# A change to a kernel

A Trainium2 kernel in raw Bass. Each change is traced through the code before it is run; then its result is given, and at the end why.

## The inputs

The reference program's inputs, by name, type and shape:

~~~text
x: float32 [8, 256, 256]
ctx_1024: float32 [8, 256, 256]
g_xattn: float32 [1]
g_ffn: float32 [1]
L0_xattn_Wq: float32 [256, 256]
L0_xattn_Wk: float32 [256, 256]
L0_xattn_Wv: float32 [256, 256]
L0_ffn_clip_x: float32 [1]
L0_ffn_clip_down: float32 [1]
L0_ffn_w_gate: float32 [704, 256]
L0_ffn_w_up: float32 [704, 256]
L0_ffn_w_down: float32 [256, 704]
~~~

## The kernel

This version passes the check below. Parts that the changes do not touch are left out, as marked.

~~~python
from contextlib import ExitStack
import concourse.bass as bass
from concourse import mybir
P = 128
F32 = mybir.dt.float32
BF16 = mybir.dt.bfloat16
I16 = mybir.dt.int16
ALU = mybir.AluOpType
ACT = mybir.ActivationFunctionType
AX = mybir.AxisListType
B, S, D, I = 8, 256, 256, 704
KT = D // P
QT = S // P
NT = B * QT
HALF = B * S // 2
CH = 512
FULL = I // P
REST = I - FULL * P
SLOTS = FULL + 1
STEPS = NT // 2
LAST = B - 1
HQ_BUFS = 3
QMAX = 127.0
LN_EPS = 1e-5
MASKED = -1e30
SCORE_SCALE = float(D) ** -0.5
WARM_AT_START = 10
WARM_BEFORE_MAX = 2
WARM_AT_BARRIER2 = 7
FIRST_SLOTS = 6
SECOND_ACT_SLOTS = 7
THIRD_ACT_SLOTS = 7
def gated_block(nc, x, xc_in, wq_in, wk_in, wvT_in, scalars_in, wgu_in, wd_in, out):
    assert S == 256 and D == 256 and REST == P // 2 and B == 8 and HALF == 2 * CH
    with ExitStack() as stack:
        def sb(name, shape, dt=F32):
            return stack.enter_context(nc.sbuf_tensor(name, shape, dt))
        def sem(name):
            return stack.enter_context(nc.semaphore(name))
        xs = sb("xs", [P, NT, D])
        shared = sb("shared", [P, (2 * FULL + 1) * HALF])
        XC = B * 2 * KT * S
        xc = shared[:, 0:XC].rearrange("p (b n t s) -> p b n t s", b=B, n=2, t=KT)
        wgu = shared[:, XC:XC + SLOTS * 2 * D].rearrange("p (s n d) -> p s n d", s=SLOTS, n=2)
        hid = shared[:].rearrange("p (s n) -> p s n", n=HALF)
        wq_sb = sb("wq_sb", [P, KT, D])
        wk_sb = sb("wk_sb", [P, KT, D])
        wvT = sb("wvT", [P, KT, D])
        wvT_g = sb("wvT_g", [P, KT, D])
        wd = sb("wd", [P, KT, SLOTS * P])
        scalars = sb("scalars", [P, 4])
        tanh_g = sb("tanh_g", [P, 2])
        exp_clip = sb("exp_clip", [P, 2])
        one_exp = sb("one_exp", [P, 2])
        sig_clip = sb("sig_clip", [P, 2])
        clip_scale = sb("clip_scale", [P, 2])
# ... lines 57 to 89 left out
        xmax_all = sb("xmax_all", [P, B - 2 + 2 * QT])
        wmax = sb("wmax", [P, SLOTS, 2])
        wscale = sb("wscale", [P, SLOTS, 2])
        winv = sb("winv", [P, SLOTS, 2])
        wgu_i16 = sb("wgu_i16", [P, 2, 2, D], I16)
        wgu_q = sb("wgu_q", [P, SLOTS, 2, D], BF16)
        wdmax = sb("wdmax", [P, KT])
        wdscale = sb("wdscale", [P, KT])
        wdinv = sb("wdinv", [P, KT])
        wd_i16 = sb("wd_i16", [P, KT, SLOTS * P], I16)
        wd_q = sb("wd_q", [P, KT, SLOTS * P], BF16)
        wguT = sb("wguT", [P, SLOTS, 2, KT, P], BF16)
        wdT = sb("wdT", [P, FULL, D], BF16)
        wdT_rest = sb("wdT_rest", [P, 2, D], BF16)
# ... lines 104 to 106 left out
        act_inv = sb("act_inv", [P, 2])
# ... lines 108 to 115 left out
        out_scale = sb("out_scale", [P, KT])
        hq_i16 = [ints[:, p * (2 * FULL + 1) * P:(p + 1) * (2 * FULL + 1) * P].rearrange("p (s n) -> p s n", n=P)
                  for p in range(HQ_BUFS)]
        hq = [sb(f"hq{p}", [P, 2 * FULL + 1, P], BF16) for p in range(HQ_BUFS)]
        ps = stack.enter_context(nc.psum_tensor("ps", [P, 8, CH], F32))
        U, V0, V1, SC, AT, X2, RB, WT = range(8)
        VB = (V0, V1, WT, V0, V1, WT, V0, V1)
        TB = (U, V0, V1, SC, X2, WT, AT, RB)
        TURN_ORDER = (5, 0, 1, 2, 4, 3, 6, 7)
        def bank(n):
            return ps[:, n, :]
        def bank2(n):
            return ps[:, n, :].rearrange("p (t d) -> p t d", t=2)
        def inverse2(b):
            return rstd2[:, b] if b < LAST - 1 else xfactor[:, B - 2 + QT * (b - B + 2):B - 2 + QT * (b - B + 3)]
        def xn2_rows(b):
            return xn2[:, QT * b:QT * (b + 1), :]
        def turned(b):
            return TURN_ORDER.index(b) + 1
        def ctxT(b):
            return xc[:, b, 0]
        def xT(b):
            return xc[:, b, 1]
        def query_bank(b, f):
            return bank(SC)[:, 0:S] if b == 0 and f == 1 else bank2(U)[:, f, :]
        x1T = xn2[:].rearrange("p t d -> p (t d)").rearrange("p (c t n) -> p c t n", c=STEPS, t=KT)
        X1T_BANKS = (6, 7, 0, 1, 2, 3, 4, 5)
        def down_half(c, t):
            if c in (0, STEPS - 1):
                return ps[:, 6 + t, 0:2 * P]
            return bank2(c - 1)[:, t, :]
# ... lines 147 to 213 left out
        x1_turned = sem("x1_turned")
        x1T_ready = sem("x1T_ready")
        col_max_done = sem("col_max_done")
        clip_diag_done = sem("clip_diag_done")
        max_spread = sem("max_spread")
        act_scale_done = sem("act_scale_done")
        act_inv_done = sem("act_inv_done")
        gu_scale_done = sem("gu_scale_done")
        xq_int_act = sem("xq_int_act")
# ... lines 223 to 232 left out
        out_scale_done = sem("out_scale_done")
        hq_int_act = sem("hq_int_act")
        hq_int_dve = sem("hq_int_dve")
        hq_int_pool = sem("hq_int_pool")
        hq_ready = sem("hq_ready")
        down_done = sem("down_done")
        res_done = sem("res_done")
        stored = sem("stored")
        X_GROUPS = ((0, 1), (1, 2), (2, 4), (4, 6), (6, 8))
        def x_group(b):
            return 0 if b == 0 else 1 if b == 1 else 1 + b // 2
        block = stack.enter_context(nc.Block())
        @block.sync
        def _(sp):
            def load_x(n):
                b0, b1 = X_GROUPS[n]
                sp.dma_start(xs[:, QT * b0:QT * b1, :], x[:, QT * b0:QT * b1, :]).then_inc(x_here[n], 16)
            def load_xc(b):
                sp.dma_start(xc[:, b], xc_in[b]).then_inc(xc_here[b - 2], 16)
            def load_wgu(n):
                sp.dma_start(wgu[:, 2 * n:2 * n + 2], wgu_in[:, 2 * n:2 * n + 2]).then_inc(wgu_here[n], 16)
            sp.dma_start(wk_sb[:], wk_in).then_inc(wk_here, 16)
            sp.dma_start(xT(0), xc_in[0, :, 1]).then_inc(xT_here[0], 16)
            sp.dma_start(ctxT(0), xc_in[0, :, 0]).then_inc(c_here[0], 16)
            load_x(1)
            sp.dma_start(xT(1), xc_in[1, :, 1]).then_inc(xT_here[1], 16)
            sp.dma_start(ctxT(1), xc_in[1, :, 0]).then_inc(c_here[1], 16)
            sp.wait_ge(wv_here, 16)
            load_x(2)
            load_xc(2)
            load_wgu(0)
            load_xc(3)
            load_wgu(1)
            load_x(3)
            load_xc(4)
            sp.dma_start(wd[:], wd_in).then_inc(wd_here, 16)
            load_xc(5)
            load_wgu(2)
            load_x(4)
            load_xc(6)
            load_xc(7)
            for c in range(STEPS - 1):
                sp.wait_ge(res_done, c + 1)
                sp.dma_start(out[:, c], x1T[:, c]).then_inc(stored, 16)
            for t in range(KT):
                sp.wait_ge(res_done, STEPS + t)
                sp.dma_start(out[:, STEPS - 1, t], x1T[:, STEPS - 1, t]).then_inc(stored, 16)
            sp.wait_ge(stored, 16 * (STEPS + 1))
        @block.gpsimd
        def _(pool):
            nc.gpsimd.memset(dense[:], 1.0).then_inc(dense_set, 1)
            nc.gpsimd.memset(ones[:], 1.0).then_inc(ones_set, 1)
            nc.gpsimd.memset(ident[:], 0.0).then_inc(zeroed, 1)
            nc.gpsimd.memset(causal[:], 0.0).then_inc(zeroed, 1)
            nc.gpsimd.memset(minus_half[:], -0.5).then_inc(consts, 1)
            pool.wait_ge(zeroed, 2)
            nc.gpsimd.affine_select(out=ident[:], in_=ident[:], compare_op=ALU.not_equal, fill=1.0, base=0,
                                    pattern=[[-1, P]], channel_multiplier=1).then_inc(consts, 1)
            nc.gpsimd.affine_select(out=causal[:, 0:P], in_=causal[:, 0:P], compare_op=ALU.is_ge, fill=MASKED, base=0,
                                    pattern=[[1, P]], channel_multiplier=-1).then_inc(consts, 1)
            pool.wait_ge(consts, 3)
            nc.gpsimd.tensor_copy(ident_bf[:], ident[:]).then_inc(consts, 1)
            nc.gpsimd.memset(wdT_rest[:], 0.0).then_inc(rest_zeroed, 1)
            nc.gpsimd.memset(xfactor[:], 1.0).then_inc(factors_set, 1)
            def inverse_deviation1(b):
                pool.wait_ge(mv1_done, b + 1)
                nc.gpsimd.tensor_scalar(var1[:, b], mv1[:, b, :, 1], LN_EPS, 1.0, ALU.add, ALU.mult).then_inc(
                    var1_done, 1)
                pool.wait_ge(var1_done, b + 1)
                nc.gpsimd.tensor_tensor(rstd1[:, b], var1[:, b], minus_half[:], ALU.pow).then_inc(rstd1_done, 1)
            def inverse_deviation2(b):
                pool.wait_ge(mv2_done, b + 1 if b < LAST else B + 1)
                nc.gpsimd.tensor_scalar(var2[:, b], mv2[:, b, :, 1], LN_EPS, 1.0, ALU.add, ALU.mult).then_inc(
                    var2_done, 1)
                pool.wait_ge(var2_done, b + 1)
                if b == LAST - 1:
                    pool.wait_ge(factors_set, 1)
                nc.gpsimd.tensor_tensor(inverse2(b), var2[:, b], minus_half[:], ALU.pow).then_inc(rstd2_done, 1)
            def apply2(b):
                nc.gpsimd.tensor_scalar(neg_mean[:, b], mv2[:, b, :, 0], -1.0, 1.0, ALU.mult, ALU.mult).then_inc(
                    neg_mean_done, 1)
                pool.wait_ge(neg_mean_done, b + 1)
                pool.wait_ge(rstd2_done, b + 1)
                for t in range(QT):
                    last = nc.gpsimd.tensor_scalar(xn2[:, QT * b + t, :], xs[:, QT * b + t, :], neg_mean[:, b, t:t + 1],
                                                   rstd2[:, b, t:t + 1], ALU.add, ALU.mult)
                last.then_inc(xn2_ready, 1)
            for b in range(3):
                inverse_deviation1(b)
            pool.wait_ge(tanh_done, 1)
            pool.wait_ge(wv_here, 16)
            nc.gpsimd.tensor_scalar(wvT_g[:].rearrange("p k d -> p (k d)"), wvT[:].rearrange("p k d -> p (k d)"),
                                    tanh_g[:, 0:1], 1.0, ALU.mult, ALU.mult).then_inc(wv_g_ready, 1)
            for b in range(B):
                if 1 <= b < LAST:
                    inverse_deviation2(b - 1)
                    apply2(b - 1)
                if b == LAST - 1:
                    pool.wait_ge(wdint_done, KT)
                    nc.gpsimd.tensor_copy(wd_q[:], wd_i16[:]).then_inc(wd_q_done, 1)
                if b + 3 < B:
                    inverse_deviation1(b + 3)
            for b in (LAST - 1, LAST):
                inverse_deviation2(b)
            for b in (LAST - 1, LAST):
                pool.wait_ge(rstd2_done, b + 1)
                pool.wait_ge(neg_dev_done, QT * (b - LAST + 2))
                for t in range(QT):
                    last = nc.gpsimd.tensor_scalar(xn2[:, QT * b + t, :], neg_dev[:, QT * (b - LAST + 1) + t, :],
                                                   inverse2(b)[:, t:t + 1], -1.0, ALU.mult, ALU.mult)
                last.then_inc(xn2_ready, 1)
            pool.wait_ge(act_inv_done, 1)
            pool.wait_ge(xn2T_ready, 2)
            nc.gpsimd.tensor_scalar(xq_i16[:, :, 2 * CH:3 * CH], xn2T[:], act_inv[:, 0:1], 1.0, ALU.mult,
                                    ALU.mult).then_inc(xq_int_pool, 1)
            pool.wait_ge(act_scale_done, 1)
            nc.gpsimd.tensor_scalar(gu_scale[:].rearrange("p s n -> p (s n)"), wscale[:].rearrange("p s n -> p (s n)"),
                                    act_scale[:, 0:1], 1.0, ALU.mult, ALU.mult).then_inc(gu_scale_done, 1)
            for i in range(FULL):
                pool.wait_ge(silu_done[1], i + 1)
                pool.wait_ge(up_out_done, i + 1)
                nc.gpsimd.tensor_tensor(hid[:, 2 * i + 1, :], up_sb[i % 2][:], silu1[i % 2][:],
                                        ALU.mult).then_inc(hid_done[1], 1)
            pool.wait_ge(act_scale_done, 2)
            nc.gpsimd.tensor_scalar(out_scale[:], wdscale[:], act_scale[:, 1:2], tanh_g[:, 1:2], ALU.mult,
                                    ALU.mult).then_inc(out_scale_done, 1)
            pool.wait_ge(act_inv_done, 2)
            for c in (2, 3):
                pool.wait_ge(hq_ready, c - 1)
                nc.gpsimd.tensor_scalar(hq_i16[c % HQ_BUFS][:, THIRD_ACT_SLOTS:, :],
                                        hid[:, THIRD_ACT_SLOTS:, c * P:(c + 1) * P], act_inv[:, 1:2], 1.0, ALU.mult,
                                        ALU.mult).then_inc(hq_int_pool, 1)
        @block.tensor
        def _(pe):
            def warm_up(products, bk):
                for _ in range(products):
                    nc.tensor.matmul(bank(bk), dense[:, 0:P], dense[:], start=True, stop=True)
            def keep_warm(products, bk):
                for _ in range(products):
                    nc.tensor.matmul(bank(bk)[:, 0:P], ones[:], ones[:], start=True, stop=True)
            def values_tile(b, k):
                weights = wvT_g if b == LAST else wvT
                for e in range(KT):
                    last = nc.tensor.matmul(bank2(VB[b])[:, k, :], ctxT(b)[:, e, k * P:(k + 1) * P], weights[:, e, :],
                                            start=(e == 0), stop=(e == KT - 1))
                return last
            def values(b):
                if b >= 2:
                    pe.wait_ge(xc_here[b - 2], 16)
                if b >= 3:
                    pe.wait_ge(vh_ready, b - 2)
                if b == LAST:
                    pe.wait_ge(wv_g_ready, 1)
                for k in range(QT):
                    last = values_tile(b, k)
                last.then_inc(v_done, 1)
            def project_queries(b):
                if b == 1:
                    pe.wait_ge(xT_here[b], 16)
                else:
                    pe.wait_ge(xc_here[b - 2], 16)
                for f in range(KT):
                    for e in range(KT):
                        last = nc.tensor.matmul(query_bank(b, f), a_sb[:, e, f * P:(f + 1) * P], xT(b)[:, e, :],
                                                start=(e == 0), stop=(e == KT - 1))
                    last.then_inc(u_done, 1)
            def spread_deviation(b):
                pe.wait_ge(rstd1_done, b + 1)
                if b >= 1:
                    pe.wait_ge(rbc_ready, b)
                for t in range(QT):
                    last = nc.tensor.transpose(bank(RB)[:, t * P:(t + 1) * P],
                                               rstd1[:, b, t:t + 1].to_broadcast([P, P]), ident[:])
                last.then_inc(rb_done, 1)
            def scores(b):
                pe.wait_ge(uT_ready, KT * (b + 1))
                for k, (c0, n) in enumerate(((0, S), (S, P))):
                    for f in range(KT):
                        last = nc.tensor.matmul(bank(SC)[:, c0:c0 + n], ctxT(b)[:, f, k * P:(k + 1) * P],
                                                uT[b % 2][:, f, k * P:S], start=(f == 0), stop=(f == KT - 1))
                last.then_inc(scores_done, 1)
            def attend(b):
                p = b % 2
                pe.wait_ge(exp_done, b + 1)
                pe.wait_ge(vh_ready, b + 1)
                if b >= 1:
                    pe.wait_ge(x1_done, b)
                nc.tensor.matmul(bank2(AT)[:, 0, :], probs0[p][:, 0:P], vh[p][:, 0, :], start=True, stop=True)
                nc.tensor.matmul(bank2(AT)[:, 1, :], probs0[p][:, P:S], vh[p][:, 0, :], start=True, stop=False)
                nc.tensor.matmul(bank2(AT)[:, 1, :], probs1[p][:], vh[p][:, 1, :], start=False,
                                 stop=True).then_inc(attn_done, 1)
            def transposes2(b):
                pe.wait_ge(xn2_ready, b + 1)
                for e in range(KT):
                    for t in range(QT):
                        last = nc.tensor.transpose(bank2(TB[b])[:, e, t * P:(t + 1) * P],
                                                   xn2[:, QT * b + t, e * P:(e + 1) * P], ident[:])
                last.then_inc(tr2_done, 1)
            def turn_gate_up(n, bk):
                pe.wait_ge(wgu_q_done, 2 * n + 2)
                view = ps[:, bk, :].bitcast(BF16).rearrange("p (s n k i) -> p s n k i", s=2, n=2, k=KT)
                for s in range(2):
                    for g in range(2):
                        for k in range(KT):
                            last = nc.tensor.transpose(view[:, s, g, k, :],
                                                       wgu_q[:, 2 * n + s, g, k * P:(k + 1) * P], ident_bf[:])
                last.then_inc(wgu_tr, 1)
            def turn_down(n, bk):
                pe.wait_ge(wd_q_done, 1)
                view = ps[:, bk, :].bitcast(BF16)[:, 0:3 * D].rearrange("p (s h) -> p s h", s=3)
                for s in range(3):
                    i0 = (3 * n + s) * P
                    for t in range(KT):
                        last = nc.tensor.transpose(view[:, s, t * P:(t + 1) * P], wd_q[:, t, i0:i0 + P], ident_bf[:])
                last.then_inc(wd_tr, 1)
            def spread_max(n, bk):
                pe.wait_ge(clip_diag_done, 2)
                pe.wait_ge(col_max_done, n + 1)
                nc.tensor.matmul(bank(bk)[:, 0:P], col_max[:, n:n + 1].to_broadcast([P, P]), clip_diag[:, n, :],
                                 start=True, stop=True).then_inc(max_spread, 1)
# ... lines 453 to 526 left out
            def gate_banks_read(half):
                return silu_done[half]
            def up_banks_read(half):
                return hid_done[0] if half == 0 else up_out_done
            def gate_input(half, c, k):
                if half == 0:
                    pe.wait_ge(xq_ready, KT * c + k + 1)
                elif k == 0:
                    pe.wait_ge(xq_ready, 2 * KT + c + 1)
            def hidden(i, half):
                for g, (read, done) in enumerate(((gate_banks_read(half), gate_done[half]),
                                                  (up_banks_read(half), up_done[half]))):
                    if i > 0:
# ... lines 540 to 555 left out
            for c in range(2):
                for g, done in enumerate((gate_done[0], up_done[0])):
                    for half in range(2):
                        rows = slice(half * REST, (half + 1) * REST)
                        for k in range(KT):
                            col = (2 * half + c) * CH
                            last = nc.tensor.matmul(ps[rows, 2 * g + c, :], wguT[:, FULL, g, k, rows],
                                                    xq[:, k, col:col + CH], start=(k == 0), stop=(k == KT - 1))
                    last.then_inc(done, 1)
# ... lines 565 to 567 left out
            def turn_x1(c):
                for t in range(KT):
                    for half in range(2):
                        last = nc.tensor.transpose(bank(X1T_BANKS[c])[:, (2 * t + half) * P:(2 * t + half + 1) * P],
                                                   xs[:, STEPS * half + c, t * P:(t + 1) * P], ident[:])
                last.then_inc(x1_turned, 1)
            pe.wait_ge(up_out_done, FULL)
# ... lines 575 to 577 left out
            turn_x1(2)
            turn_x1(3)
            pe.wait_ge(hid_done[0], FULL + 2)
            turn_x1(4)
            turn_x1(5)
            pe.wait_ge(wdT_ready, 4)
            turn_x1(6)
            turn_x1(7)
            pe.wait_ge(x1T_ready, 2)
            spread_max(1, 7)
            keep_warm(WARM_AT_BARRIER2, 6)
            def down_products(c, t, slots):
                cols = slice(t * P, (t + 1) * P)
                for i in slots:
                    if i < FULL:
                        nc.tensor.matmul(down_half(c, t), wdT[:, i, cols],
                                         hq[c % HQ_BUFS][:, 2 * i:2 * i + 2, :].rearrange("p h n -> p (h n)"),
                                         start=(i == 0), stop=False)
                    else:
                        for half in range(2):
                            last = nc.tensor.matmul(down_half(c, t)[:, half * P:(half + 1) * P],
                                                    wdT_rest[:, half, cols], hq[c % HQ_BUFS][:, 2 * FULL, :],
                                                    start=False, stop=(half == 1))
                        last.then_inc(down_done, 1)
            first = FIRST_SLOTS // 2
            for part, slots in enumerate((range(0, first), range(first, SLOTS))):
                pe.wait_ge(hq_ready, part + 1)
                for t in range(KT):
                    down_products(0, t, slots)
            for c in range(1, STEPS):
                pe.wait_ge(hq_ready, c + 2)
                if c < STEPS - 1:
                    pe.wait_ge(x1T_ready, c + 2)
                else:
                    pe.wait_ge(res_done, 1)
                for t in range(KT):
                    down_products(c, t, range(SLOTS))
        @block.scalar
        def _(act):
            act.dma_start(wq_sb[:], wq_in).then_inc(wq_here, 16)
            act.dma_start(xs[:, 0:QT, :], x[:, 0:QT, :]).then_inc(x_here[0], 16)
            act.dma_start(wvT[:], wvT_in).then_inc(wv_here, 16)
            act.dma_start(scalars[:], scalars_in).then_inc(scalars_here, 16)
            def deviation_out(b):
                act.wait_ge(rb_done, b + 1)
                nc.scalar.copy(r_bc[b % 2][:], bank(RB)[:, 0:S]).then_inc(rbc_ready, 1)
            def exponentials(b):
                p = b % 2
                act.wait_ge(max_done, b + 1)
                first = nc.scalar.activation(probs0[p][:], neg_scores[p][:, 0:S], ACT.Exp, bias=neg_max[:, b, 0:1], scale=-1.0,
                                     accum_out=row_sum[:, b, 0:1])
                if b == LAST:
                    first.then_inc(exp_done, 1)
                    act.wait_ge(max_done, b + 2)
                nc.scalar.activation(probs1[p][:], neg_scores[p][:, S:S + P], ACT.Exp, bias=neg_max[:, b, 1:2],
                                     scale=-1.0, accum_out=row_sum[:, b, 1:2]).then_inc(exp_done, 1)
            def values_out(b):
                act.wait_ge(v_done, b + 1)
                act.wait_ge(inv_sum_done, b + 1)
                for k in range(QT):
                    if b == LAST and k == 1:
                        act.wait_ge(inv_sum_done, b + 2)
                    last = nc.scalar.activation(vh[b % 2][:, k, :], bank2(VB[b])[:, k, :], ACT.Copy,
                                                scale=inv_sum[:, b, k:k + 1])
                    if b == LAST and k == 0:
                        last.then_inc(vh_ready, 1)
                last.then_inc(vh_ready, 1)
            def quantise_weights(s):
                p = s % 2
                act.wait_ge(winv_done, s // 2 + 1)
                for g in range(2):
                    last = nc.scalar.activation(wgu_i16[:, p, g, :], wgu[:, s, g, :], ACT.Copy,
                                                scale=winv[:, s, g:g + 1])
                last.then_inc(wint_done, 1)
                act.wait_ge(wint_done, s + 1)
                nc.scalar.copy(wgu_q[:, s].rearrange("p n d -> p (n d)"),
                               wgu_i16[:, p].rearrange("p n d -> p (n d)")).then_inc(wgu_q_done, 1)
            def quantise_down_weights(t):
                act.wait_ge(wdinv_done, 1)
                nc.scalar.activation(wd_i16[:, t, :], wd[:, t, :], ACT.Copy, scale=wdinv[:, t:t + 1]).then_inc(
                    wdint_done, 1)
            def wguT_out(n, bk):
                act.wait_ge(wgu_tr, n + 1)
                nc.scalar.copy(wguT[:, 2 * n:2 * n + 2].rearrange("p s n k i -> p (s n k i)"),
                               ps[:, bk, :].bitcast(BF16)).then_inc(wguT_ready, 1)
            def wdT_out():
                act.wait_ge(wd_tr, 1)
                nc.scalar.copy(wdT[:, 0:3, :].rearrange("p s h -> p (s h)"),
                               ps[:, 4, :].bitcast(BF16)[:, 0:3 * D]).then_inc(wdT_ready, 1)
                act.wait_ge(wd_tr, 2)
                nc.scalar.copy(wdT[:, 3:5, :].rearrange("p s h -> p (s h)"),
                               ps[:, 5, :].bitcast(BF16)[:, 0:2 * D]).then_inc(wdT_ready, 1)
                act.wait_ge(rest_zeroed, 1)
                for half in range(2):
                    rows = slice(half * REST, (half + 1) * REST)
                    nc.scalar.copy(wdT_rest[rows, half, :],
                                   ps[rows, 5, :].bitcast(BF16)[:, 2 * D:3 * D]).then_inc(wdT_ready, 1)
            def x1T_out(c):
                act.wait_ge(x1_turned, c + 1)
                nc.scalar.copy(x1T[:, c].rearrange("p t n -> p (t n)"), bank(X1T_BANKS[c])).then_inc(x1T_ready, 1)
            for e, bk in enumerate((X2, AT)):
                act.wait_ge(a_mm, e + 1)
# ... lines 680 to 685 left out
            for b in range(LAST - 1):
# ... lines 687 to 691 left out
                elif b <= 4:
                    quantise_weights(b + 1)
                else:
                    quantise_down_weights(0)
                if b == 1:
# ... lines 697 to 707 left out
            for t in range(QT):
                nc.scalar.activation(neg_dev[:, t, :], xs[:, NT - 2 * QT + t, :], ACT.Identity,
                                     bias=mv2[:, LAST - 1, t, 0:1], scale=-1.0).then_inc(neg_dev_done, 1)
            for t, bk in enumerate((RB, SC)):
                act.wait_ge(mv2_done, LAST + t + 1)
                nc.scalar.activation(neg_dev[:, QT + t, :], bank(bk)[:, 0:D], ACT.Identity, bias=mv2[:, LAST, t, 0:1],
                                     scale=-1.0).then_inc(neg_dev_done, 1)
            for t, bk in enumerate((RB, SC)):
                nc.scalar.copy(xs[:, NT - QT + t, :], bank(bk)[:, 0:D]).then_inc(x1_out, 1)
            for n, b in enumerate((4, 5)):
                act.wait_ge(tr2_done, turned(b))
                nc.scalar.copy(xn2T[:, :, n * S:(n + 1) * S], bank2(TB[b])).then_inc(xn2T_ready, 1)
            act.wait_ge(act_inv_done, 1)
            for b in (1, 3, 6, 7):
                act.wait_ge(tr2_done, turned(b))
                nc.scalar.activation(xq_i16[:, :, b * S:(b + 1) * S], bank2(TB[b]), ACT.Copy,
                                     scale=act_inv[:, 0:1]).then_inc(xq_int_act, 1)
            def silu_unit(i, half, p):
                act.wait_ge(gate_done[half], i + 1)
                if half == 0 and i > 0:
                    act.wait_ge(hid_done[0], i)
                if half == 1 and i > 1:
                    act.wait_ge(hid_done[1], i - 1)
                dst = silu0 if half == 0 else silu1[p]
                nc.scalar.activation(dst[:], ps[:, 4 * half:4 * half + 2, :].rearrange("p c n -> p (c n)"),
                                     ACT.Silu, scale=gu_scale[:, i, 0:1]).then_inc(silu_done[half], 1)
            def up_out(i, p):
                act.wait_ge(up_done[1], i + 1)
                nc.scalar.activation(up_sb[p][:], ps[:, 6:8, :].rearrange("p c n -> p (c n)"), ACT.Copy,
                                     scale=gu_scale[:, i, 1:2]).then_inc(up_out_done, 1)
            act.wait_ge(gu_scale_done, 1)
            act.wait_ge(silu_loaded, 1)
            for i in range(FULL):
                silu_unit(i, 0, i % 2)
                silu_unit(i, 1, i % 2)
                up_out(i, i % 2)
            act.wait_ge(hid_done[0], FULL)
            for c in range(2):
                act.wait_ge(gate_done[0], FULL + c + 1)
                nc.scalar.activation(silu0[:, c * CH:(c + 1) * CH], bank(c), ACT.Silu,
                                     scale=gu_scale[:, FULL, 0:1]).then_inc(silu_done[0], 1)
            wdT_out()
            for c in range(STEPS - 2):
                x1T_out(c)
            act.wait_ge(act_inv_done, 2)
            def hidden_ints(c, s0, s1):
                nc.scalar.activation(hq_i16[c % HQ_BUFS][:, s0:s1, :], hid[:, s0:s1, c * P:(c + 1) * P], ACT.Copy,
                                     scale=act_inv[:, 1:2]).then_inc(hq_int_act, 1)
            hidden_ints(0, 0, 3)
            hidden_ints(0, FIRST_SLOTS, FIRST_SLOTS + 3)
            hidden_ints(1, 0, SECOND_ACT_SLOTS)
            hidden_ints(2, 0, THIRD_ACT_SLOTS)
            for c in (STEPS - 2, STEPS - 1):
                x1T_out(c)
            for c in range(HQ_BUFS, STEPS):
                act.wait_ge(hq_ready, c - 1)
                hidden_ints(c, 0, THIRD_ACT_SLOTS if c == HQ_BUFS else 2 * FULL + 1)
        @block.vector
        def _(dve):
            def stats1(b):
                dve.wait_ge(x_here[x_group(b)], 16)
                for t in range(QT):
                    last = nc.vector.bn_stats(bn1[:, b, t, :], xs[:, QT * b + t, :])
                last.then_inc(bn1_done, 1)
            def variance1(b):
                dve.wait_ge(bn1_done, b + 1)
                for t in range(QT):
                    last = nc.vector.bn_aggr(mv1[:, b, t, :], bn1[:, b, t, :])
                last.then_inc(mv1_done, 1)
            def scale_queries(b, f):
                dve.wait_ge(u_done, KT * b + f + 1)
                dve.wait_ge(rbc_ready, b + 1)
                nc.vector.tensor_tensor(uT[b % 2][:, f, :], query_bank(b, f), r_bc[b % 2][:],
                                        ALU.mult).then_inc(uT_ready, 1)
            def scale_queries_whole(b):
                dve.wait_ge(u_done, KT * (b + 1))
                dve.wait_ge(rbc_ready, b + 1)
                nc.vector.tensor_tensor(uT[b % 2][:], bank2(U), r_bc[b % 2][:].unsqueeze(1).to_broadcast([P, KT, S]),
                                        ALU.mult).then_inc(uT_ready, KT)
            def row_max(b):
                dve.wait_ge(scores_done, b + 1)
                for k, (c0, n) in enumerate(((0, S), (S, P))):
                    last = nc.vector.tensor_tensor_reduce(neg_scores[b % 2][:, c0:c0 + n], bank(SC)[:, c0:c0 + n],
                                                          causal[:, 0:n], -1.0, -MASKED, ALU.add, ALU.min,
                                                          accum_out=neg_max[:, b, k:k + 1])
                    if b == LAST and k == 0:
                        last.then_inc(max_done, 1)
                last.then_inc(max_done, 1)
            def invert_sum(b):
                dve.wait_ge(exp_done, b + 1)
                nc.vector.reciprocal(inv_sum[:, b], row_sum[:, b]).then_inc(inv_sum_done, 1)
            def residual(b):
                dve.wait_ge(attn_done, b + 1)
                rows = xs[:, QT * b:QT * (b + 1), :].rearrange("p t d -> p (t d)")
                nc.vector.scalar_tensor_tensor(out=rows, in0=bank(AT), scalar=tanh_g[:, 0:1], in1=rows, op0=ALU.mult,
                                               op1=ALU.add).then_inc(x1_done, 1)
            def stats2(b):
                dve.wait_ge(x1_done, b + 1)
                for t in range(QT):
                    last = nc.vector.bn_stats(bn2[:, b, t, :], xs[:, QT * b + t, :])
                last.then_inc(bn2_done, 1)
            def variance2(b):
                dve.wait_ge(bn2_done, b + 1)
                for t in range(QT):
                    last = nc.vector.bn_aggr(mv2[:, b, t, :], bn2[:, b, t, :])
                last.then_inc(mv2_done, 1)
            def largest2(b):
                dve.wait_ge(xn2_ready, b + 1)
                nc.vector.tensor_reduce(xmax[:, b:b + 1], xn2_rows(b).rearrange("p t d -> p (t d)"), AX.X, ALU.max,
                                        apply_absolute_value=True).then_inc(xmax_done, 1)
            def weight_max(n):
                dve.wait_ge(wgu_here[n], 16)
                nc.vector.tensor_reduce(wmax[:, 2 * n:2 * n + 2, :].rearrange("p s n -> p (s n)"),
                                        wgu[:, 2 * n:2 * n + 2].rearrange("p s n d -> p (s n) d"), AX.X, ALU.max,
                                        apply_absolute_value=True).then_inc(wmax_done, 1)
            def weight_scale(n):
                dve.wait_ge(wmax_done, n + 1)
                nc.vector.tensor_scalar(wscale[:, 2 * n:2 * n + 2], wmax[:, 2 * n:2 * n + 2], 1.0 / QMAX, None,
                                        ALU.mult).then_inc(wscale_done, 1)
                dve.wait_ge(wscale_done, n + 1)
                nc.vector.reciprocal(winv[:, 2 * n:2 * n + 2], wscale[:, 2 * n:2 * n + 2]).then_inc(winv_done, 1)
# ... lines 829 to 836 left out
            def down_weight_max(t):
                if t == 0:
                    dve.wait_ge(wd_here, 16)
                nc.vector.tensor_reduce(wdmax[:, t:t + 1], wd[:, t, :], AX.X, ALU.max,
                                        apply_absolute_value=True).then_inc(wdmax_done, 1)
            def down_weight_scale():
                dve.wait_ge(wdmax_done, KT)
                nc.vector.tensor_scalar(wdscale[:], wdmax[:], 1.0 / QMAX, None, ALU.mult).then_inc(wdscale_done, KT)
                dve.wait_ge(wdscale_done, KT)
                nc.vector.reciprocal(wdinv[:], wdscale[:]).then_inc(wdinv_done, 1)
            def clip_scales():
                dve.wait_ge(exp_clip_done, 1)
                nc.vector.tensor_scalar(one_exp[:], exp_clip[:], 1.0, None, ALU.add).then_inc(clip_step, 1)
                dve.wait_ge(clip_step, 1)
                nc.vector.reciprocal(sig_clip[:], one_exp[:]).then_inc(clip_step, 1)
                dve.wait_ge(clip_step, 2)
                nc.vector.tensor_scalar(clip_scale[:], sig_clip[:], 1.0 / QMAX, None, ALU.mult).then_inc(clip_step, 1)
                dve.wait_ge(clip_step, 3)
                dve.wait_ge(consts, 2)
                for n in range(2):
                    nc.vector.tensor_scalar(clip_diag[:, n, :], ident[:], clip_scale[:, n:n + 1], None,
                                            ALU.mult).then_inc(clip_diag_done, 1)
            for b in range(2):
                stats1(b)
# ... lines 861 to 864 left out
            for b in range(LAST):
# ... lines 866 to 891 left out
                if b == LAST - 1:
                    dve.wait_ge(wgu_tr, 3)
                    nc.vector.tensor_copy(wguT[:, 4:6].rearrange("p s n k i -> p (s n k i)"),
                                          ps[:, X2, :].bitcast(BF16)).then_inc(wguT_last, 1)
                if b >= 2:
                    largest2(b - 2)
# ... lines 898 to 915 left out
            dve.wait_ge(rstd2_done, B)
            nc.vector.tensor_tensor_reduce(xmax_all[:], xmax[:], xfactor[:], 1.0, 0.0, ALU.mult, ALU.max,
                                           accum_out=col_max[:, 0:1]).then_inc(col_max_done, 1)
            def global_scale(n, bk):
                dve.wait_ge(max_spread, n + 1)
                nc.vector.tensor_reduce(act_scale[:, n:n + 1], bank(bk)[:, 0:P], AX.X, ALU.max).then_inc(
                    act_scale_done, 1)
                dve.wait_ge(act_scale_done, n + 1)
                nc.vector.reciprocal(act_inv[:, n:n + 1], act_scale[:, n:n + 1]).then_inc(act_inv_done, 1)
            global_scale(0, RB)
            def input_ints(b):
                dve.wait_ge(tr2_done, turned(b))
                nc.vector.tensor_scalar(xq_i16[:, :, b * S:(b + 1) * S], bank2(TB[b]), act_inv[:, 0:1], None,
                                        ALU.mult).then_inc(xq_int_dve, 1)
            def input_clip(k, c):
                cols = (slice(None), k, slice(c * CH, (c + 1) * CH))
                nc.vector.tensor_scalar(xq[cols], xq_i16[cols], QMAX, -QMAX - 1, ALU.min, ALU.max).then_inc(
                    xq_ready, 1)
            dve.wait_ge(act_inv_done, 1)
            for b in (0, 2):
                input_ints(b)
# ... lines 937 to 945 left out
            def product(i):
                dve.wait_ge(up_done[0], i + 1)
                dve.wait_ge(silu_done[0], i + 1)
                nc.vector.scalar_tensor_tensor(
                    out=hid[:, 2 * i, :], in0=ps[:, 2:4, :].rearrange("p c n -> p (c n)"),
                    scalar=gu_scale[:, i, 1:2], in1=silu0[:], op0=ALU.mult, op1=ALU.mult).then_inc(hid_done[0], 1)
            def largest_hidden(n, first, count):
                nc.vector.tensor_reduce(hmax[:, n:n + 1],
                                        hid[:, first:first + count, :].rearrange("p s n -> p (s n)"), AX.X, ALU.max,
                                        apply_absolute_value=True).then_inc(hmax_done, 1)
            dve.wait_ge(gu_scale_done, 1)
# ... lines 957 to 960 left out
                product(i)
                dve.wait_ge(hid_done[1], i)
                dve.wait_ge(hid_done[0], i + 1)
                largest_hidden(i, 2 * i - 1, 2)
            for c in range(2):
                cols = slice(c * CH, (c + 1) * CH)
                dve.wait_ge(up_done[0], FULL + c + 1)
                dve.wait_ge(silu_done[0], FULL + c + 1)
                nc.vector.scalar_tensor_tensor(out=hid[:, 2 * FULL, cols], in0=bank(2 + c),
                                               scalar=gu_scale[:, FULL, 1:2], in1=silu0[:, cols], op0=ALU.mult,
                                               op1=ALU.mult).then_inc(hid_done[0], 1)
            dve.wait_ge(hid_done[1], FULL)
            dve.wait_ge(hid_done[0], FULL + 2)
            largest_hidden(FULL, 2 * FULL - 1, 2)
            dve.wait_ge(hmax_done, FULL + 1)
            nc.vector.tensor_reduce(col_max[:, 1:2], hmax[:], AX.X, ALU.max).then_inc(col_max_done, 1)
            global_scale(1, 7)
            dve.wait_ge(act_inv_done, 2)
            def hidden_ints(c, s0, s1):
                nc.vector.tensor_scalar(hq_i16[c % HQ_BUFS][:, s0:s1, :], hid[:, s0:s1, c * P:(c + 1) * P],
                                        act_inv[:, 1:2], None, ALU.mult).then_inc(hq_int_dve, 1)
            def hidden_clip(c, s0, s1):
                nc.vector.tensor_scalar(hq[c % HQ_BUFS][:, s0:s1, :], hq_i16[c % HQ_BUFS][:, s0:s1, :], QMAX, -QMAX - 1,
                                        ALU.min, ALU.max).then_inc(hq_ready, 1)
            def finish(c, t):
                return nc.vector.scalar_tensor_tensor(out=x1T[:, c, t, :], in0=down_half(c, t),
                                                      scalar=out_scale[:, t:t + 1], in1=x1T[:, c, t, :], op0=ALU.mult,
                                                      op1=ALU.add)
            def finish_step(c):
                dve.wait_ge(down_done, KT * (c + 1))
                dve.wait_ge(x1T_ready, c + 1)
                for t in range(KT):
                    last = finish(c, t)
                last.then_inc(res_done, 1)
            hidden_ints(0, 3, FIRST_SLOTS)
            hidden_ints(0, FIRST_SLOTS + 3, 2 * FULL + 1)
            dve.wait_ge(hq_int_dve, 1)
            dve.wait_ge(hq_int_act, 1)
            hidden_clip(0, 0, FIRST_SLOTS)
            hidden_ints(1, SECOND_ACT_SLOTS, 2 * FULL + 1)
            dve.wait_ge(hq_int_dve, 2)
            dve.wait_ge(hq_int_act, 2)
            hidden_clip(0, FIRST_SLOTS, 2 * FULL + 1)
            dve.wait_ge(hq_int_dve, 3)
            dve.wait_ge(hq_int_act, 3)
            hidden_clip(1, 0, 2 * FULL + 1)
            dve.wait_ge(out_scale_done, 1)
            for c in range(2, STEPS):
                dve.wait_ge(hq_int_act, c + 2)
                if c <= HQ_BUFS:
                    dve.wait_ge(hq_int_pool, c - 1)
                if c >= HQ_BUFS:
                    dve.wait_ge(down_done, KT * (c - HQ_BUFS + 1))
                hidden_clip(c, 0, 2 * FULL + 1)
                finish_step(c - 2)
            finish_step(STEPS - 2)
            dve.wait_ge(x1T_ready, STEPS)
            for t in range(KT):
                dve.wait_ge(down_done, KT * (STEPS - 1) + t + 1)
                finish(STEPS - 1, t).then_inc(res_done, 1)
def kernel(**inputs):
    import numpy as np
    import concourse.bacc as bacc
    from concourse.bass_utils import run_bass_kernel_spmd
    given = {name: np.ascontiguousarray(value) for name, value in inputs.items()}
    def turned(a):
        return a.transpose(0, 2, 1).reshape(B, KT, P, S).transpose(0, 2, 1, 3)
    def by_rows(a):
        return a.reshape(KT, P, D).transpose(1, 0, 2)
    def slots(a):
        rest = a[FULL * P:I]
        return np.concatenate([a[0:FULL * P], rest, rest]).reshape(SLOTS, P, D).transpose(1, 0, 2)
    down = given["L0_ffn_w_down"].reshape(KT, P, I).transpose(1, 0, 2)
    scalars = np.concatenate([given[name].reshape(1) for name in
                              ("g_xattn", "g_ffn", "L0_ffn_clip_x", "L0_ffn_clip_down")])
    arrays = {
        "x": given["x"].reshape(NT, P, D).transpose(1, 0, 2),
        "xc": np.stack([turned(given["ctx_1024"]), turned(given["x"])], axis=2),
        "wq": by_rows(given["L0_xattn_Wq"]),
        "wk": by_rows(given["L0_xattn_Wk"]),
        "wvT": by_rows(given["L0_xattn_Wv"].T),
        "scalars": np.broadcast_to(scalars, (P, 4)),
        "wgu": np.stack([slots(given["L0_ffn_w_gate"]), slots(given["L0_ffn_w_up"])], axis=2),
        "wd": np.concatenate([down, down[:, :, FULL * P:I]], axis=2),
    }
    arrays = {f"in_{name}": np.ascontiguousarray(a) for name, a in arrays.items()}
    nc = bacc.Bacc("TRN2", target_bir_lowering=False, num_devices=1)
    args = [nc.dram_tensor(name, a.shape, mybir.dt.from_np(a.dtype), kind="ExternalInput").ap()
            for name, a in arrays.items()]
    out = nc.dram_tensor("out_0", (P, STEPS, 2, D), F32, kind="ExternalOutput").ap()
    gated_block(nc, *args, out)
    r = run_bass_kernel_spmd(nc, [arrays], core_ids=[0])
    packed = np.asarray(r.results[0]["out_0"])
    packed = packed.reshape(P, STEPS, KT, 2, P).transpose(3, 1, 4, 2, 0)
    return np.ascontiguousarray(packed).reshape(np.shape(inputs["x"]))
~~~

## The check

Each version is built for the chip and then run in the instruction-level simulator with its race detector on. The run must end, and the outputs must be finite and agree with the reference within bounds. A version can fail by a data race, a semaphore race, a deadlock, NaN or inf, wrong values, a read of memory that it has not written, or a refusal by the build. The simulator fills memory that was never written with NaN and refuses most reads of bytes that still belong to an earlier tile. The race detector takes semaphore waits and drains, with what follows from them, as order. Queue order serves between TensorE's matmuls and transposes, except in the row-tile case below; on another engine it does not order a compute instruction's write after an earlier compute instruction's read, whatever the distance. It also counts as data races, when nothing orders them, two engines on one PSUM bank and 32-partition quadrant, reads included; two matmuls from different row tiles of one tiling mode into one bank and quadrant; and two Pool instructions in which different Q7 cores both read or both write the same 16 partitions, the cores being counted from each operand's start partition. A wait on an engine's compute instruction covers its earlier compute instructions. Most reads of SBUF or PSUM bytes last written under another tensor's name are refused, padding included.

## Change 1, to the kernel above

~~~diff
--- before.py
+++ after.py
@@ -27,9 +27,8 @@
 WARM_AT_START = 10
 WARM_BEFORE_MAX = 2
 WARM_AT_BARRIER2 = 7
-FIRST_SLOTS = 6
 SECOND_ACT_SLOTS = 7
-THIRD_ACT_SLOTS = 7
+LATER_ACT_SLOTS = 8
 def gated_block(nc, x, xc_in, wq_in, wk_in, wvT_in, scalars_in, wgu_in, wd_in, out):
     assert S == 256 and D == 256 and REST == P // 2 and B == 8 and HALF == 2 * CH
     with ExitStack() as stack:
@@ -271,13 +270,13 @@
             load_x(4)
             load_xc(6)
             load_xc(7)
-            for c in range(STEPS - 1):
-                sp.wait_ge(res_done, c + 1)
-                sp.dma_start(out[:, c], x1T[:, c]).then_inc(stored, 16)
+            for n, (c0, c1) in enumerate(((0, 1), (1, 3), (3, 5), (5, 6), (6, 7))):
+                sp.wait_ge(res_done, n + 1)
+                sp.dma_start(out[:, c0:c1], x1T[:, c0:c1]).then_inc(stored, 16)
             for t in range(KT):
-                sp.wait_ge(res_done, STEPS + t)
+                sp.wait_ge(res_done, 6 + t)
                 sp.dma_start(out[:, STEPS - 1, t], x1T[:, STEPS - 1, t]).then_inc(stored, 16)
-            sp.wait_ge(stored, 16 * (STEPS + 1))
+            sp.wait_ge(stored, 16 * 7)
         @block.gpsimd
         def _(pool):
             nc.gpsimd.memset(dense[:], 1.0).then_inc(dense_set, 1)
@@ -353,15 +352,18 @@
                 pool.wait_ge(up_out_done, i + 1)
                 nc.gpsimd.tensor_tensor(hid[:, 2 * i + 1, :], up_sb[i % 2][:], silu1[i % 2][:],
                                         ALU.mult).then_inc(hid_done[1], 1)
+            def hidden_ints(c, s0):
+                nc.gpsimd.tensor_scalar(hq_i16[c % HQ_BUFS][:, s0:, :], hid[:, s0:, c * P:(c + 1) * P],
+                                        act_inv[:, 1:2], 1.0, ALU.mult, ALU.mult).then_inc(hq_int_pool, 1)
+            pool.wait_ge(act_inv_done, 2)
+            hidden_ints(1, SECOND_ACT_SLOTS)
             pool.wait_ge(act_scale_done, 2)
             nc.gpsimd.tensor_scalar(out_scale[:], wdscale[:], act_scale[:, 1:2], tanh_g[:, 1:2], ALU.mult,
                                     ALU.mult).then_inc(out_scale_done, 1)
-            pool.wait_ge(act_inv_done, 2)
-            for c in (2, 3):
-                pool.wait_ge(hq_ready, c - 1)
-                nc.gpsimd.tensor_scalar(hq_i16[c % HQ_BUFS][:, THIRD_ACT_SLOTS:, :],
-                                        hid[:, THIRD_ACT_SLOTS:, c * P:(c + 1) * P], act_inv[:, 1:2], 1.0, ALU.mult,
-                                        ALU.mult).then_inc(hq_int_pool, 1)
+            for c in range(2, STEPS):
+                if c >= HQ_BUFS:
+                    pool.wait_ge(hq_ready, c)
+                hidden_ints(c, LATER_ACT_SLOTS)
         @block.tensor
         def _(pe):
             def warm_up(products, bk):
@@ -599,13 +601,12 @@
                                                     wdT_rest[:, half, cols], hq[c % HQ_BUFS][:, 2 * FULL, :],
                                                     start=False, stop=(half == 1))
                         last.then_inc(down_done, 1)
-            first = FIRST_SLOTS // 2
-            for part, slots in enumerate((range(0, first), range(first, SLOTS))):
+            for part, slots in enumerate(((0, 1), (2, 3), (4, 5))):
                 pe.wait_ge(hq_ready, part + 1)
                 for t in range(KT):
                     down_products(0, t, slots)
             for c in range(1, STEPS):
-                pe.wait_ge(hq_ready, c + 2)
+                pe.wait_ge(hq_ready, c + 3)
                 if c < STEPS - 1:
                     pe.wait_ge(x1T_ready, c + 2)
                 else:
@@ -753,15 +754,15 @@
             def hidden_ints(c, s0, s1):
                 nc.scalar.activation(hq_i16[c % HQ_BUFS][:, s0:s1, :], hid[:, s0:s1, c * P:(c + 1) * P], ACT.Copy,
                                      scale=act_inv[:, 1:2]).then_inc(hq_int_act, 1)
-            hidden_ints(0, 0, 3)
-            hidden_ints(0, FIRST_SLOTS, FIRST_SLOTS + 3)
+            hidden_ints(0, 0, 2)
+            hidden_ints(0, 4, 8)
             hidden_ints(1, 0, SECOND_ACT_SLOTS)
-            hidden_ints(2, 0, THIRD_ACT_SLOTS)
-            for c in (STEPS - 2, STEPS - 1):
-                x1T_out(c)
-            for c in range(HQ_BUFS, STEPS):
-                act.wait_ge(hq_ready, c - 1)
-                hidden_ints(c, 0, THIRD_ACT_SLOTS if c == HQ_BUFS else 2 * FULL + 1)
+            for c in range(2, STEPS):
+                if c >= HQ_BUFS:
+                    act.wait_ge(hq_ready, c)
+                hidden_ints(c, 0, LATER_ACT_SLOTS)
+                if c in (4, 5):
+                    x1T_out(c + 2)
         @block.vector
         def _(dve):
             def stats1(b):
@@ -982,6 +983,12 @@
             def hidden_clip(c, s0, s1):
                 nc.vector.tensor_scalar(hq[c % HQ_BUFS][:, s0:s1, :], hq_i16[c % HQ_BUFS][:, s0:s1, :], QMAX, -QMAX - 1,
                                         ALU.min, ALU.max).then_inc(hq_ready, 1)
+            def clip_whole(c):
+                dve.wait_ge(hq_int_act, c + 2)
+                dve.wait_ge(hq_int_pool, c)
+                if c >= HQ_BUFS:
+                    dve.wait_ge(down_done, KT * (c - HQ_BUFS + 1))
+                hidden_clip(c, 0, 2 * FULL + 1)
             def finish(c, t):
                 return nc.vector.scalar_tensor_tensor(out=x1T[:, c, t, :], in0=down_half(c, t),
                                                       scalar=out_scale[:, t:t + 1], in1=x1T[:, c, t, :], op0=ALU.mult,
@@ -992,28 +999,38 @@
                 for t in range(KT):
                     last = finish(c, t)
                 last.then_inc(res_done, 1)
-            hidden_ints(0, 3, FIRST_SLOTS)
-            hidden_ints(0, FIRST_SLOTS + 3, 2 * FULL + 1)
+            def finish_pair(c, t):
+                dve.wait_ge(down_done, KT * (c + 2))
+                dve.wait_ge(x1T_ready, c + 2)
+                both = nc.vector.scalar_tensor_tensor(out=x1T[:, c:c + 2, t, :], in0=ps[:, c - 1:c + 1, t * S:(t + 1) * S],
+                                                      scalar=out_scale[:, t:t + 1], in1=x1T[:, c:c + 2, t, :],
+                                                      op0=ALU.mult, op1=ALU.add)
+                if t == KT - 1:
+                    both.then_inc(res_done, 1)
+            hidden_ints(0, 2, 4)
             dve.wait_ge(hq_int_dve, 1)
             dve.wait_ge(hq_int_act, 1)
-            hidden_clip(0, 0, FIRST_SLOTS)
-            hidden_ints(1, SECOND_ACT_SLOTS, 2 * FULL + 1)
+            hidden_clip(0, 0, 4)
+            hidden_ints(0, 8, 2 * FULL + 1)
+            dve.wait_ge(hq_int_act, 2)
+            hidden_clip(0, 4, 8)
             dve.wait_ge(hq_int_dve, 2)
-            dve.wait_ge(hq_int_act, 2)
-            hidden_clip(0, FIRST_SLOTS, 2 * FULL + 1)
-            dve.wait_ge(hq_int_dve, 3)
-            dve.wait_ge(hq_int_act, 3)
-            hidden_clip(1, 0, 2 * FULL + 1)
+            hidden_clip(0, 8, 2 * FULL + 1)
+            clip_whole(1)
+            clip_whole(2)
             dve.wait_ge(out_scale_done, 1)
-            for c in range(2, STEPS):
-                dve.wait_ge(hq_int_act, c + 2)
-                if c <= HQ_BUFS:
-                    dve.wait_ge(hq_int_pool, c - 1)
-                if c >= HQ_BUFS:
-                    dve.wait_ge(down_done, KT * (c - HQ_BUFS + 1))
-                hidden_clip(c, 0, 2 * FULL + 1)
-                finish_step(c - 2)
-            finish_step(STEPS - 2)
+            finish_step(0)
+            clip_whole(3)
+            clip_whole(4)
+            finish_pair(1, 0)
+            clip_whole(5)
+            finish_pair(1, 1)
+            clip_whole(6)
+            finish_pair(3, 0)
+            clip_whole(7)
+            finish_pair(3, 1)
+            finish_step(5)
+            finish_step(6)
             dve.wait_ge(x1T_ready, STEPS)
             for t in range(KT):
                 dve.wait_ge(down_done, KT * (STEPS - 1) + t + 1)
~~~

### Trace

1. The diff, hunk by hunk.
 - Constants: `FIRST_SLOTS` and `THIRD_ACT_SLOTS` go; `LATER_ACT_SLOTS = 8` arrives.
 - SP: seven stores, covering steps 0, 1-2, 3-4, 5, 6 and the two halves of 7, waiting on `res_done` 1..5 and then 6, 7; final `stored` wait 112.
 - Pool: converts hidden slots 7..10 for c=1 and 8..10 for c=2..7 (`hq_i16`, `hq_int_pool`); `out_scale` now comes after the first of them.
 - PE: step 0 runs in three parts; later steps wait `hq_ready` c+3.
 - Act: new slot ranges; `x1T_out(6)` and `x1T_out(7)` move behind `hidden_ints` of c=4 and c=5.
 - DVE: `clip_whole`, `finish_pair` over two PSUM banks, and a new order of clips and finishes.

2. Constants: FULL = 704//128 = 5, REST = 64, SLOTS = 6, 2*FULL+1 = 11 hidden slots, STEPS = 8, KT = 2. The removed names have no remaining use in the printed lines. Left-out lines are hidden and are not guessed at.

3. Does every slot of step 0 get its integers before its clip? Act writes 0..1 (`hq_int_act` 1) and 4..7 (2). DVE writes 2..3 (`hq_int_dve` 1) and 8..10 (2). `hidden_clip(0, 0, 4)` waits dve 1 and act 1; `hidden_clip(0, 4, 8)` waits act 2; `hidden_clip(0, 8, 2 * FULL + 1)` waits dve 2. All 11 slots are covered, and the same-engine reads have semaphore waits.

4. Step 1: Act writes 0..6 (act 3), Pool 7..10 (pool 1). `clip_whole(1)` waits `hq_int_act` 3 and `hq_int_pool` 1. Step 2: Act 0..7 (act 4), Pool 8..10 (pool 2); waits 4 and 2. Step 7: waits act 9 and pool 7; Act has made 2+7 = 9 increments and Pool 7. The counts fit, and each of these semaphores has a single incrementing engine.

5. `hq_ready` values: step 0 gives 1, 2, 3; step c gives c+3, ending at 10. PE part 0 uses i = 0, 1, hence hidden slots 0..3, after 1. Part 1 uses slots 4..7 after 2. Part 2 uses i = 4 (slots 8, 9) and i = 5 (slot 10) after 3. For c=1 PE waits 4, and for c=7 it waits 10. Each is the exact clip count.

6. Is `hq_i16` overwritten too early? For c=3 Act and Pool wait `hq_ready` 3, which is the last clip of step 0. For c=4 they wait 4, `clip_whole(1)`; for c=7 they wait 7, `clip_whole(4)`. Slot 7 of buffer 1 passes from Pool (c=1) to Act (c=4); `clip_whole(1)` waited `hq_int_pool` 1, so that write is ordered too. DVE's step 0 integers in buffer 0 precede the third clip through `hq_int_dve` 2.

7. Buffers 1 and 2 have a first use without an `hq_ready` wait. Pool now enters both right after `act_inv_done` 2, and Act does the same. The buffers are views of `ints`, whose allocation is left out. `act_inv_done` 2 comes from `global_scale(1, 7)` on DVE, after its printed `input_clip` work and after all hidden products. Pool's operand `hid[:, 7:]` is likewise ordered: DVE waited `hid_done[1]` FULL and `hid_done[0]` FULL+2 before the maximum behind that inverse.

8. Is `hq` itself safe? `clip_whole(3)` waits `down_done` 2, step 0 finished; c=7 waits 10, step 4 finished. PE increments `down_done` once per (c, t) after the last product, two per step. The Trainium skill's page on TensorE says matmuls start and complete in program order, so each count also covers the earlier reads.

9. PSUM: `down_half` uses banks 6 and 7 for c=0 and c=7, and bank c-1 otherwise. Bank c-1 held the turned residual c+1, and PE waits `x1T_ready` c+2. With the move, c=5 waits 7 (`x1T_out(6)` reads bank 4) and c=6 waits 8 (`x1T_out(7)` reads bank 5). While Act reads bank 4 or 5, can DVE or PE be there? PE cannot enter them before those counts, and DVE reads bank 4 only in `finish_step(5)` after `down_done` 12. No collision arises there.

10. `finish_pair(1, t)` reads `ps[:, 0:2, t * S:(t + 1) * S]`, banks 0 and 1, the places of steps 1 and 2. Its wait `down_done` KT*3 = 6 means both steps are complete, so PE has left both banks. `finish_pair(3, t)` reads banks 2 and 3 after 10, steps 3 and 4 complete. `x1T_ready` 3 and 5 cover the residuals of both pairs and Act's last reads of banks 0 to 3.

11. Shapes: in0 is [128, 2, 256] and `x1T[:, c:c + 2, t, :]` is [128, 2, 256] with a step of 512 elements. There is one PSUM tensor input, one SBUF tensor input and a [P, 1] SBUF scalar. The Trainium skill's PSUM page limits a VectorE instruction to one PSUM tensor input, which holds here. Its advanced details page allows one instruction to read several PSUM banks.

12. Does the accumulation survive the split of step 0? t=0 and t=1 use separate banks 6 and 7, starting at i=0 only. The other steps share a bank between halves, but t=0 finishes before t=1 starts; clearing bits keeps data, so t=0's finished sums stay.

13. Could the new order deadlock? DVE at `finish_step(0)` needs down 2, from clips already issued. `clip_whole(4)` needs down 4, step 1, with `hq_ready` 4 and x1T 3. `finish_pair(1, 0)` needs 6, step 2, with ready 5. `clip_whole(6)` needs 8, step 3, with ready 6. `finish_pair(3, 0)` needs 10, step 4, with ready 7 from `clip_whole(4)` and x1T 6. `finish_step(5)` needs step 5 with ready 8 and x1T 7; Act reached `x1T_out(6)` after `hq_ready` 4 only. `finish_step(6)` needs ready 9 and x1T 8, the latter after `hq_ready` 5. Step 7 needs ready 10 and `res_done` 1. Act's and Pool's last wait is 7, met before `clip_whole(5)`. Every wait looks back to earlier work.

14. `res_done`: step 0 gives 1, pair 1-2 gives 2 on its t=1 instruction only, pair 3-4 gives 3, steps 5 and 6 give 4 and 5, and the halves of 7 give 6 and 7. The SP waits match. In each pair the t=0 finish precedes t=1 on DVE, so by the check's rule the wait covers both. PE's reuse of banks 6 and 7 on `res_done` 1 still means `finish_step(0)`. Seven DMAs give `stored` 112, waited in full.

15. `out_scale` moved behind `hidden_ints(1, ...)` on Pool, but DVE keeps `dve.wait_ge(out_scale_done, 1)` before its first finish. Its inputs still sit behind `act_scale_done` 2. All new Pool operands start at partition 0, so the core assignment is unchanged between instructions.

16. Weighing: no fault stands. The riskiest new access is the two-bank read of `finish_pair`; `dve.wait_ge(down_done, KT * (c + 2))` closes it. The remaining doubt lies in hidden lines and the builder's handling of the strided operand. The forecast is a pass.

Verdict before the run: it passes the check (chance of passing: 91 in 100).

### Result

The version passed the check. It also gave the right result on a Trainium2 chip.

## Why change 1 passed

A near version failed with a data race:

~~~text
PsumBankConflict: PSUM bank conflict (core 0): DVE READ(ps) and the earlier PE WRITE(ps) both use PSUM bank 1, partitions 0-31, and nothing orders them: the earlier instruction is PE instruction #401 and engine DVE is only synchronized with PE instructions through #394.
Prior Instruction I-796 :  PE Matmult out=[dt.float32@ps_set+896:[[4096, 128], [1, 128]]] in=[dt.bfloat16@hq2_set+1280:[[1408, 128], [1, 128]], dt.bfloat16@wdT_rest_set+384:[[512, 128], [1, 128]]] start_tensor_calc=False stop_tensor_calc=True tile_size=(128, 128) tile_position=(0, 0)  update:S[down_done]++1
[cut]
~~~

From that version to this one:

~~~diff
--- before.py
+++ after.py
@@ -1001,5 +1001,5 @@
                 last.then_inc(res_done, 1)
             def finish_pair(c, t):
-                dve.wait_ge(down_done, KT * (c + 1) + t + 1)
+                dve.wait_ge(down_done, KT * (c + 2))
                 dve.wait_ge(x1T_ready, c + 2)
                 both = nc.vector.scalar_tensor_tensor(out=x1T[:, c:c + 2, t, :], in0=ps[:, c - 1:c + 1, t * S:(t + 1) * S],
~~~

The easiest place to break is `finish_pair`. One VectorE instruction reads `ps[:, c - 1:c + 1, t * S:(t + 1) * S]`, so even its t=0 half touches the bank of step c+1, where PE writes both t halves.

`dve.wait_ge(down_done, KT * (c + 2))` keeps it right. `down_done` rises once per (c, t), so 6 for c=1 and 10 for c=3 mean that both halves of both steps are finished.

The near version waited `KT * (c + 1) + t + 1`. For c=1, t=0 that is 5, which covers step 2's t=0 product but not t=1. The message's matmul writes at `ps_set+896`, which is 512 + 384, columns 384 to 511 of bank 1. It reads `hq2` at 1280, which is slot 10, and `wdT_rest` at 384, which is half 1 and the t=1 columns. It is therefore the last product of step 2, t=1, whose own `down_done` increment is the sixth. The part of the message shown prints the PE write but not the DVE instruction. Its #394 lies seven PE instructions before #401, and one (c, t) of `down_products` has seven matmuls, so DVE had waited only for the fifth increment; `finish_pair(1, 0)` is the reader that waits for 5. Its columns, 0 to 255, are disjoint from those written.

The deciding rule is that two engines on one bank and quadrant conflict whatever the columns. The check's rules count it so, and the message names only the bank and the partitions as what both use.

The trace in hindsight. The forecast was right. Step 10 decided it: `down_done` 6 and 10 mean that both steps of a pair are complete, so PE has left both banks.

Step 10 is false in part: "`x1T_ready` 3 and 5 cover the residuals of both pairs and Act's last reads of banks 0 to 3". By `X1T_BANKS`, residuals 3 and 5 are read from banks 1 and 3, which need counts 4 and 6. Those come through PE's `pe.wait_ge(x1T_ready, c + 2)` at c=2 and c=4, and then `down_done`.

Step 12 is also false in part: "The other steps share a bank between halves" does not hold for step 7, which by `down_half` uses banks 6 and 7 as step 0 does. Its conclusion stands, since separate banks cannot clear each other's bits.

Step 7 rested on left-out lines: the allocation of `ints` and the calls of `input_clip`. The run settles that doubt and the builder's handling of the two-bank operand.

To carry over. When separate PSUM reads are merged into one VectorE instruction spanning several banks, check that its wait covers every TensorE write to each bank it touches, including writes to columns it does not read.
